# A change to a kernel

A Trainium2 kernel in Tile for eight cores. Each change is traced through the code before it is run; then its result is given, and at the end why.

## The reference

~~~python
import numpy as np
import jax
import jax.numpy as jnp
def _softmax(x, axis=-1):
    return jax.nn.softmax(x, axis=axis)
def _gelu(x):
    return jax.nn.gelu(x, approximate=True)
def _silu(x):
    return jax.nn.silu(x)
def _sigmoid(x):
    return jax.nn.sigmoid(x)
def _layernorm(x, axis=-1, eps=1e-5):
    m = jnp.mean(x, axis=axis, keepdims=True)
    v = jnp.var(x, axis=axis, keepdims=True)
    return (x - m) / jnp.sqrt(v + eps)
def _scatter_add(tgt, idx, src, axis=0):
    return tgt.at[idx].add(src)
def _segment_sum(src, seg, n):
    return jax.ops.segment_sum(src, seg, n)
kernel_name = 'mk_conv_preact_d2_conv_nchw512_fcde54'
def setup_float32(seed: int = 0):
    np.random.seed(seed)
    _w = jnp.asarray
    def _rec_inputs():
        import jax
        import jax.numpy as jnp
        _gk = jax.random.key(0)
        x = -0.0002928 + 1 * jax.random.normal(jax.random.fold_in(_gk, 1), (8, 512, 32, 32), jnp.float32)
        return x
    x = _rec_inputs()
    def _L0_conv_setup():
        import jax, jax.numpy as jnp
        import numpy as np
        N_GROUPS = 32
        N_HEADS = 8
        GN_EPS = 1e-05
        key = jax.random.key(0)
        k1, k2, k3 = jax.random.split(key, 3)
        B, C, H, W = (8, 512, 32, 32)
        x = jax.random.normal(k1, (B, C, H, W), dtype=jnp.float32)
        gn_w = jnp.ones((C,), dtype=jnp.float32)
        gn_b = jnp.zeros((C,), dtype=jnp.float32)
        qkv_w = jax.random.normal(k2, (3 * C, C), dtype=jnp.float32) * 0.02
        qkv_b = jnp.zeros((3 * C,), dtype=jnp.float32)
        proj_w = jax.random.normal(k3, (C, C), dtype=jnp.float32) * 0.02
        proj_b = jnp.zeros((C,), dtype=jnp.float32)
        return {'x': x, 'gn_w': gn_w, 'gn_b': gn_b, 'qkv_w': qkv_w, 'qkv_b': qkv_b, 'proj_w': proj_w, 'proj_b': proj_b}
    _L0_conv_all = _L0_conv_setup()
    _L0_conv_in = {k: v for k, v in _L0_conv_all.items() if k in ('gn_w', 'gn_b', 'qkv_w', 'qkv_b', 'proj_w', 'proj_b', )}
    del _L0_conv_all
    def _L1_conv_setup():
        import jax, jax.numpy as jnp
        import numpy as np
        B, C, H, W = (4, 512, 32, 32)
        HEADS = 8
        EPS = 1e-05
        key = jax.random.key(0)
        ks = jax.random.split(key, 9)
        s = 1.0 / np.sqrt(C)
        return {'x': jax.random.normal(ks[0], (B, C, H, W), dtype=jnp.float32), 'w_q': jax.random.normal(ks[1], (C, C), dtype=jnp.float32) * s, 'w_k': jax.random.normal(ks[2], (C, C), dtype=jnp.float32) * s, 'w_v': jax.random.normal(ks[3], (C, C), dtype=jnp.float32) * s, 'w_head': jax.random.normal(ks[4], (HEADS, HEADS), dtype=jnp.float32) * (1.0 / np.sqrt(HEADS)), 'in_gamma': jnp.ones((HEADS,), dtype=jnp.float32) + 0.1 * jax.random.normal(ks[5], (HEADS,), dtype=jnp.float32), 'in_beta': 0.1 * jax.random.normal(ks[6], (HEADS,), dtype=jnp.float32), 'w_proj': jax.random.normal(ks[7], (C, C), dtype=jnp.float32) * s, 'b_proj': 0.02 * jax.random.normal(ks[8], (C,), dtype=jnp.float32)}
    _L1_conv_all = _L1_conv_setup()
    _L1_conv_in = {k: v for k, v in _L1_conv_all.items() if k in ('w_q', 'w_k', 'w_v', 'w_head', 'in_gamma', 'in_beta', 'w_proj', 'b_proj', )}
    del _L1_conv_all
    return {
        "x": x,
        "L0_conv_gn_w": _L0_conv_in["gn_w"],
        "L0_conv_gn_b": _L0_conv_in["gn_b"],
        "L0_conv_qkv_w": _L0_conv_in["qkv_w"],
        "L0_conv_qkv_b": _L0_conv_in["qkv_b"],
        "L0_conv_proj_w": _L0_conv_in["proj_w"],
        "L0_conv_proj_b": _L0_conv_in["proj_b"],
        "L1_conv_w_q": _L1_conv_in["w_q"],
        "L1_conv_w_k": _L1_conv_in["w_k"],
        "L1_conv_w_v": _L1_conv_in["w_v"],
        "L1_conv_w_head": _L1_conv_in["w_head"],
        "L1_conv_in_gamma": _L1_conv_in["in_gamma"],
        "L1_conv_in_beta": _L1_conv_in["in_beta"],
        "L1_conv_w_proj": _L1_conv_in["w_proj"],
        "L1_conv_b_proj": _L1_conv_in["b_proj"],
    }
def reference_float32(x, L0_conv_gn_w, L0_conv_gn_b, L0_conv_qkv_w, L0_conv_qkv_b, L0_conv_proj_w, L0_conv_proj_b, L1_conv_w_q, L1_conv_w_k, L1_conv_w_v, L1_conv_w_head, L1_conv_in_gamma, L1_conv_in_beta, L1_conv_w_proj, L1_conv_b_proj):
    import jax
    import jax.numpy as jnp
    def _L0_conv_ref(x, gn_w, gn_b, qkv_w, qkv_b, proj_w, proj_b):
        import jax, jax.numpy as jnp
        import numpy as np
        N_GROUPS = 32
        N_HEADS = 8
        GN_EPS = 1e-05
        b, c, h, w = x.shape
        t = h * w
        xf = x.reshape(b, c, t)
        xg = xf.reshape(b, N_GROUPS, c // N_GROUPS * t)
        mean = jnp.mean(xg, axis=-1, keepdims=True)
        var = jnp.var(xg, axis=-1, keepdims=True)
        normed = ((xg - mean) * jax.lax.rsqrt(var + GN_EPS)).reshape(b, c, t)
        normed = normed * gn_w[None, :, None] + gn_b[None, :, None]
        qkv = jnp.einsum('oc,bct->bot', qkv_w, normed) + qkv_b[None, :, None]
        q, k, v = jnp.split(qkv, 3, axis=1)
        ch = c // N_HEADS
        scale = 1.0 / np.sqrt(np.sqrt(ch)).astype(np.float32)
        q = (q * scale).reshape(b * N_HEADS, ch, t)
        k = (k * scale).reshape(b * N_HEADS, ch, t)
        v = v.reshape(b * N_HEADS, ch, t)
        weight = jnp.einsum('bct,bcs->bts', q, k)
        weight = jax.nn.softmax(weight.astype(jnp.float32), axis=-1).astype(q.dtype)
        a = jnp.einsum('bts,bcs->bct', weight, v).reshape(b, c, t)
        out = jnp.einsum('oc,bct->bot', proj_w, xf + a) + proj_b[None, :, None]
        return out.reshape(b, -1, h, w)
    def _L1_conv_ref(x, w_q, w_k, w_v, w_head, in_gamma, in_beta, w_proj, b_proj):
        import jax, jax.numpy as jnp
        import numpy as np
        B, C, H, W = (4, 512, 32, 32)
        HEADS = 8
        EPS = 1e-05
        b, c, h, w = x.shape
        heads = w_head.shape[0]
        hd = c // heads
        t = h * w
        scale = hd ** (-0.5)
        xf = x.reshape(b, c, t)
        q = jnp.einsum('oc,bct->bot', w_q, xf).reshape(b, heads, hd, t)
        k = jnp.einsum('oc,bct->bot', w_k, xf).reshape(b, heads, hd, t)
        v = jnp.einsum('oc,bct->bot', w_v, xf).reshape(b, heads, hd, t)
        attn = jnp.einsum('bhdq,bhdT->bhqT', q, k) * scale
        attn = jnp.einsum('gh,bhqT->bgqT', w_head, attn)
        attn = jax.nn.softmax(attn, axis=-1)
        mean = jnp.mean(attn, axis=(-2, -1), keepdims=True)
        var = jnp.var(attn, axis=(-2, -1), keepdims=True)
        attn = (attn - mean) / jnp.sqrt(var + EPS)
        attn = attn * in_gamma[None, :, None, None] + in_beta[None, :, None, None]
        out = jnp.einsum('bhqT,bhdT->bhqd', attn, v)
        out = out.reshape(b, t, c)
        out = out @ w_proj.T + b_proj
        return out.transpose(0, 2, 1).reshape(b, c, h, w)
    def _gn(v, G=32, eps=1e-5):
        B_, C_, H_, W_ = v.shape
        g = v.reshape(B_, G, C_ // G, H_, W_)
        m = jnp.mean(g, axis=(2, 3, 4), keepdims=True)
        s = jnp.var(g, axis=(2, 3, 4), keepdims=True)
        return ((g - m) / jnp.sqrt(s + eps)).reshape(v.shape)
    def _ln_c(v, eps=1e-6):
        m = jnp.mean(v, axis=1, keepdims=True)
        s = jnp.var(v, axis=1, keepdims=True)
        return (v - m) / jnp.sqrt(s + eps)
    def _ln_t(v, eps=1e-5):
        m = jnp.mean(v, axis=-1, keepdims=True)
        s = jnp.var(v, axis=-1, keepdims=True)
        return (v - m) / jnp.sqrt(s + eps)
    def _to_tokens(v):
        B_, C_, H_, W_ = v.shape
        return v.reshape(B_, C_, H_ * W_).transpose(0, 2, 1)
    def _from_tokens(t, like):
        B_, C_, H_, W_ = like.shape
        return t.transpose(0, 2, 1).reshape(B_, C_, H_, W_)
    x = x + _L0_conv_ref(_gn(x), L0_conv_gn_w, L0_conv_gn_b, L0_conv_qkv_w, L0_conv_qkv_b, L0_conv_proj_w, L0_conv_proj_b)
    x = x + _L1_conv_ref(_gn(x), L1_conv_w_q, L1_conv_w_k, L1_conv_w_v, L1_conv_w_head, L1_conv_in_gamma, L1_conv_in_beta, L1_conv_w_proj, L1_conv_b_proj)
    return x
def setup_inputs():
    return {k: jnp.asarray(v).astype(jnp.bfloat16) for k, v in setup_float32(0).items()}
def reference(**inputs):
    out = reference_float32(**{k: v.astype(jnp.float32) for k, v in inputs.items()})
    return jax.tree.map(lambda v: v.astype(jnp.bfloat16), out)
~~~

## The kernel

This version passes the check below. Parts that the changes do not touch are left out, as marked.

~~~python
from concourse import bass, mybir
from concourse.libnrt import PhysicalAddress, get_dma_mask_from_physical, logical_to_physical_core_id
F32 = mybir.dt.float32
BF = mybir.dt.bfloat16
ACTF = mybir.ActivationFunctionType
ALU = mybir.AluOpType
AX = mybir.AxisListType
Z_LO = 2.0**-40
Z_HI = 2.0**40
ALL_OK = 128.0 * 128.0
PE = mybir.EngineType.PE
POOL = mybir.EngineType.Pool
P = 128
C = 512
T = 1024
H = 8
D = 64
CT = C // P
TT = T // P
def input_shard_spec():
    return {}
def kernel(tc, ins, outs):
    nc = tc.nc
    out = outs[0]
    x_d = ins["x"].rearrange("b (ct p) h w -> p (b ct) (h w)", p=P)
    const = tc.sbuf_pool(name="const", bufs=1)
    keep = tc.sbuf_pool(name="keep", bufs=1)
    with const as const:
        with keep as keep, tc.manual_schedule(engines={PE}):
            tiles = _body(tc, nc, ins, out, x_d, const, keep)
        _exact(tc, nc, ins, out, x_d, tiles)
def _body(tc, nc, ins, out, x_d, const, keep):
    mm = nc.tensor.matmul
    dve = nc.vector
    act = nc.scalar
    pool = nc.gpsimd
    ps_cm = tc.psum_pool(name="ps", bufs=1)
    psum = ps_cm.__enter__()
    ring = [psum.tile([P, 1024], F32, name=f"ring{i}") for i in range(3)]
    turn = [0]
    def big():
        turn[0] += 1
        return ring[turn[0] % 3]
    def small(shape, dtype=F32, name="small"):
        return psum.tile(shape, dtype, name=name, tag="small", bufs=2)
    l0_cm = tc.sbuf_pool(name="l0", bufs=1)
    l0 = l0_cm.__enter__()
    x_sb = l0.tile([P, CT, T], BF, name="x_sb")
    pid = nc.sync.partition_id()
    for ct in range(CT):
        nc.sync.dma_start(out=x_sb[:, ct, :], in_=x_d[:, bass.ds(pid * CT + ct, 1), :].rearrange("p o t -> p (o t)"))
    qkvT = l0.tile([P, CT, 3 * C], BF, name="qkvT")
    wq = ins["L0_conv_qkv_w"]
    for o, n in ((0, 128), (512, 128), (1024, 512), (640, 384), (128, 384)):
        nc.sync.dma_start_transpose(out=qkvT[:, :, o : o + n], in_=wq[o : o + n, :])
    pjT = l0.tile([P, CT, C], BF, name="pjT")
    nc.sync.dma_start_transpose(out=pjT[:], in_=ins["L0_conv_proj_w"][:, :])
    w1T = []
    for k in ("L1_conv_w_q", "L1_conv_w_k", "L1_conv_w_v", "L1_conv_w_proj"):
        t = keep.tile([P, CT, C], BF, name="T" + k, tag=f"w1T{len(w1T)}")
        nc.sync.dma_start_transpose(out=t[:], in_=ins[k][:, :])
        w1T.append(t)
    cols_raw = const.tile([P, 28], BF, name="cols_raw")
    cols = const.tile([P, 28], F32, name="cols")
    col = {}
    off = 0
    for k, n in (("L0_conv_gn_w", CT), ("L0_conv_gn_b", CT), ("L0_conv_qkv_b", 12), ("L0_conv_proj_b", CT),
                 ("L1_conv_b_proj", CT)):
        nc.scalar.dma_start(out=cols_raw[:, off : off + n], in_=ins[k].rearrange("(n p) -> p n", p=P))
        col[k] = cols[:, off : off + n]
        off += n
    rows_raw = const.tile([P, 2, H], BF, name="rows_raw")
    rows = const.tile([P, 2, H], F32, name="rows")
# ... lines 74 to 78 left out
    wcol_raw = const.tile([P, H], BF, name="wcol_raw")
    for h in range(H):
        src = ins["L1_conv_w_head"][:, h : h + 1].rearrange("g o -> o g").broadcast_to([16, H])
        nc.scalar.dma_start(out=wcol_raw[16 * h : 16 * h + 16, :], in_=src)
    def spin(n, src):
        ps = small([P, 512], name="spin")
        for _ in range(n):
            mm(ps[:], src[:, 0:P], src[:, 0:512], start=True, stop=True)
    gmat = const.tile([P, 8, 16], F32, name="gmat")
    pool.memset(gmat[:], 1.0 / 16.0)
# ... lines 89 to 93 left out
    neg_half = const.tile([P, 4], F32, name="neg_half")
    pool.memset(neg_half[:], -0.5)
    ident = const.tile([P, P], BF, name="ident")
# ... lines 97 to 99 left out
    ones_f = const.tile([P, P], F32, name="ones_f")
    pool.memset(ones_f[:], 1.0)
    ones_b = const.tile([P, 1], BF, name="ones_b")
    pool.memset(ones_b[:], 1.0)
    def rpow(o):
        n = o.shape[-1]
        pool.tensor_tensor(out=o, in0=o, in1=neg_half[:, 0:n], op=ALU.pow)
    def group_sums(mv, ct):
        m, v = mv[:, ct, 0:1], mv[:, ct, 1:2]
        dve.scalar_tensor_tensor(out=v, in0=m, scalar=m, in1=v, op0=ALU.mult, op1=ALU.add)
    def group_mm(mv, ct):
        ps = small([P, 2], name="gn_ps")
        mm(ps[:], gmat2, mv[:, ct, :], start=True, stop=True)
        return ps
    bst = keep.tile([P, CT, 2, 6], F32, name="bst")
    mv0 = keep.tile([P, CT, 2], F32, name="mv0")
    nv0 = keep.tile([P, CT], F32, name="nv0")
    g0 = keep.tile([P, CT], F32, name="g0")
    rr0 = keep.tile([P, CT, 2], F32, name="rr0")
    ab0 = keep.tile([P, CT, 3], F32, name="ab0")
    xn = l0.tile([P, CT, T], BF, name="xn")
    x1 = l0.tile([P, CT, T], BF, name="x1")
# ... lines 122 to 127 left out
        ps = group_mm(mv0, ct)
# ... lines 129 to 148 left out
    dmod = const.tile([P, 16], F32, name="dmod")
    dve.tensor_reduce(out=dmod[:], in_=ident[:].rearrange("p (h q) -> p q h", q=16), axis=AX.X, op=ALU.add)
    wi = const.tile([P, H, 16], BF, name="wi")
    dve.tensor_tensor(out=wi[:], in0=wcol_raw[:].unsqueeze(2).broadcast_to([P, H, 16]),
                      in1=dmod[:].unsqueeze(1).broadcast_to([P, H, 16]), op=ALU.mult)
    evac_rr = [0]
    def copy_any(o, i):
        evac_rr[0] += 1
        if evac_rr[0] % 8 in (1, 4, 6):
            act.copy(out=o, in_=i)
        else:
            dve.tensor_copy(o, i)
    qT = l0.tile([P, CT, T], BF, name="qT")
    kT = l0.tile([P, CT, T], BF, name="kT")
    v1 = l0.tile([P, TT, H, D + 1], BF, name="v1")
    pool.memset(v1[:, :, :, D : D + 1], 1.0)
    def qk_piece(dst, off, hp, th):
        ps = small([P, 512], name="qk_ps")
        o = off + hp
        for ct in range(CT):
            mm(ps[:], qkvT[:, ct, o * P : o * P + P], xn[:, ct, th * 512 : th * 512 + 512],
               start=ct == 0, stop=ct == CT - 1)
        dve.tensor_scalar(out=dst[:, hp, th * 512 : th * 512 + 512], in0=ps[:], scalar1=qkvb[:, o : o + 1],
                          scalar2=None, op0=ALU.add)
    def v_piece(dst, xin, w, woff, tt, eng):
        ps = small([P, 512], name="v_ps")
        for ct in range(CT):
            mm(ps[:], xin[:, ct, tt * P : tt * P + P], w[:, ct, woff : woff + 512],
               start=ct == 0, stop=ct == CT - 1)
        o = dst[:, tt, :, 0:D]
        i = ps[:].rearrange("p (h d) -> p h d", d=D)
        if eng == 0:
            act.copy(out=o, in_=i)
        else:
            dve.tensor_copy(o, i)
    def wave(jobs, xin, evac, between=()):
        pss = [big() for _ in jobs]
        for ct in range(CT):
            for (w, o), ps in zip(jobs, pss):
                for th in range(2):
                    mm(ps[:, th * 512 : th * 512 + 512], w[:, ct, o : o + P], xin[:, ct, th * 512 : th * 512 + 512],
                       start=ct == 0, stop=ct == CT - 1)
            if ct < len(between):
                between[ct]()
        for i, ps in enumerate(pss):
            evac(i, ps)
    def evac_qk0(i, ps):
        dst, o = ((qT, 0), (kT, 4))[i]
        for th in range(2):
            sl = slice(th * 512, th * 512 + 512)
            if i == 0:
                dve.tensor_scalar(out=dst[:, 0, sl], in0=ps[:, sl], scalar1=qkvb[:, o : o + 1], scalar2=None, op0=ALU.add)
            else:
                act.activation(dst[:, 0, sl], ps[:, sl], ACTF.Identity, bias=qkvb[:, o : o + 1], scale=1.0)
    spin(9, x_sb[:, 3, :])
    wave([(qkvT, 0), (qkvT, 512)], xn, evac_qk0)
    a_nat = l0.tile([P, TT, C], BF, name="a_nat")
    rall = keep.tile([P, 2, H, TT], F32, name="rall")
    rall0 = rall[:, 0]
    y0 = l0.tile([P, CT, T], BF, name="y0")
    xp = keep.tile([P, CT, T], BF, name="xp")
    bst1 = keep.tile([P, CT, 2, 6], F32, name="bst1")
    def a_transpose(tb):
        ps = small([P, CT, P], BF, name="at_ps")
        for ct in range(CT):
            nc.tensor.transpose(ps[:, ct, :], a_nat[:, tb, ct * P : ct * P + P], ident[:])
        dve.tensor_tensor(out=y0[:, :, tb * P : tb * P + P], in0=ps[:], in1=x1[:, :, tb * P : tb * P + P], op=ALU.add)
    def proj0(ot, th):
        ps = small([P, 512], name="pj_ps")
        sl = slice(th * 512, th * 512 + 512)
        for ct in range(CT):
            mm(ps[:], pjT[:, ct, ot * P : ot * P + P], y0[:, ct, sl], start=ct == 0, stop=ct == CT - 1)
        dve.scalar_tensor_tensor(out=xp[:, ot, sl], in0=ps[:], scalar=pb0[:, ot : ot + 1], in1=x_sb[:, ot, sl],
                                 op0=ALU.add, op1=ALU.add)
        dve.bn_stats(out=bst1[:, ot, th, :], in_=xp[:, ot, sl])
    fillers = {}
    def add_filler(g, t, fn, *args):
        fillers.setdefault((g, t), []).append(lambda: fn(*args))
    for tt in range(TT):
        add_filler(0, tt // 2, v_piece, v1, xn, qkvT, 2 * C, tt, 1)
    for hp in range(1, 4):
        add_filler(hp - 1, 1, qk_piece, kT, 4, hp, 0)
        add_filler(hp - 1, 2, qk_piece, kT, 4, hp, 1)
        add_filler(hp - 1, 3, qk_piece, qT, 0, hp, 0)
        add_filler(hp + 2, 1, qk_piece, qT, 0, hp, 1)
    for i in range(4):
        add_filler(5 + (i + 1) // 4, (i + 1) % 4, a_transpose, i)
        add_filler(6 + (2 * i + 1) // 4, (2 * i + 1) % 4, proj0, i, 0)
    ep_cm = tc.sbuf_pool(name="ep0", bufs=3)
    ep = ep_cm.__enter__()
    groups = [(qh, hp) for qh in range(2) for hp in range(4)]
    def av0_piece(state, k):
        e, qh, hp = state["e"], state["qh"], state["hp"]
        hh, qb = k // 4, k % 4
        h = 2 * hp + hh
        if qb == 0:
            state["po"] = small([P, 4, D + 1], name="av_ps")
        po = state["po"]
        for t in range(TT):
            mm(po[:, qb, :], e[:, t, hh, qb * P : qb * P + P], v1[:, t, h, :], start=t == 0, stop=t == TT - 1)
        if qb == 3:
            r = rall0[:, h, qh * 4 : qh * 4 + 4]
# ... lines 251 to 254 left out
    for gi, (qh, hp) in enumerate(groups):
        e = ep.tile([P, TT, 2, 512], BF, name="e0")
        for pr2 in range(4):
            pss = [big(), big()]
            for j in range(2):
                t = 2 * pr2 + j
                for hh in range(2):
                    pr = slice(64 * hh, 64 * hh + 64)
                    mm(pss[j][:, hh * 512 : hh * 512 + 512], kT[pr, hp, t * P : t * P + P],
                       qT[pr, hp, qh * 512 : qh * 512 + 512], start=True, stop=True)
                act.activation(e[:, t, :, :].rearrange("p a b -> p (a b)"), pss[j][:], ACTF.Exp, scale=0.125)
            if gi > 0 and (gi > 1 or pr2 > 0):
                for _ in range(2):
                    avq.pop(0)()
            for fn in fillers.get((gi, pr2), ()):
                fn()
        st = dict(e=e, qh=qh, hp=hp)
        avq += [lambda st=st, k=k: av0_piece(st, k) for k in range(TT)]
    for fn in avq:
        fn()
    for tb in range(4, 8):
        a_transpose(tb)
    mv1 = keep.tile([P, CT, 2], F32, name="mv1")
    mr1 = keep.tile([P, CT, 4], F32, name="mr1")
    sx = keep.tile([P, CT], BF, name="sx")
    dsx = keep.tile([P, CT], F32, name="dsx")
# ... lines 281 to 283 left out
    def gn1_head(ot):
        dve.bn_aggr(out=mv1[:, ot, :], in_=bst1[:, ot, :, :])
        group_sums(mv1, ot)
    def gn1_var(ot):
        ps = group_mm(mv1, ot)
        m, r, b, nv = (mr1[:, ot, k : k + 1] for k in range(4))
        dve.tensor_copy(m, ps[:, 0:1])
        dve.scalar_tensor_tensor(out=nv, in0=m, scalar=m, in1=ps[:, 1:2], op0=ALU.mult, op1=ALU.subtract)
        dve.tensor_scalar(out=r, in0=nv, scalar1=-1.0, scalar2=eps, op0=ALU.mult, op1=ALU.add)
        rpow(r)
    def gn1_apply(ot):
        m, r, b, nv = (mr1[:, ot, k : k + 1] for k in range(4))
        dve.scalar_tensor_tensor(out=b, in0=m, scalar=-1.0, in1=r, op0=ALU.mult, op1=ALU.mult)
        if ot % 2:
            dve.tensor_scalar(out=x2[:, ot, :], in0=xp[:, ot, :], scalar1=r, scalar2=b, op0=ALU.mult, op1=ALU.add)
        else:
            act.activation(x2[:, ot, :], xp[:, ot, :], ACTF.Identity, bias=b, scale=r)
    x2 = keep.tile([P, CT, T], BF, name="x2", tag="x2o")
    for ot in range(4):
# ... lines 303 to 310 left out
    spin(2, w1T[0][:, 0, :])
    gn1_apply(2)
    gn1_apply(3)
    ep_cm.__exit__(None, None, None)
    l0_cm.__exit__(None, None, None)
    l1 = l1_cm.__enter__()
    q2 = l1.tile([P, CT, T], BF, name="q2")
    k2 = l1.tile([P, CT, T], BF, name="k2")
    v2 = l1.tile([P, TT, H, D + 1], BF, name="v2")
    pool.memset(v2[:, :, :, D : D + 1], 1.0)
    s_keep = l1.tile([P, 4, 8, T], BF, name="s_keep")
    rall1 = rall[:, 1]
    okm = keep.tile([P, 2 * H * TT], F32, name="okm")
    okc = keep.tile([P, 1], F32, name="okc")
    oks = keep.tile([P, 1], F32, name="oks")
    oka = keep.tile([P, 8], F32, name="oka")
    pool.memset(oka[:], ALL_OK)
    bad = const.tile([P, 1], mybir.dt.int32, name="bad")
    sqall = keep.tile([P, H, 8], F32, name="sqall")
    sp_cm = tc.sbuf_pool(name="sp", bufs=2)
    sp = sp_cm.__enter__()
    sn_cm = tc.sbuf_pool(name="sn", bufs=4)
    sn = sn_cm.__enter__()
    ep1_cm = tc.sbuf_pool(name="ep1", bufs=2)
    ep1 = ep1_cm.__enter__()
    s_of = {}
    nats = {}
    def s_piece(r, hp, th, on_act=False):
        if r not in s_of:
            s_of[r] = s_keep[:, r] if r < 4 else sp.tile([P, 8, T], BF, name="s_tmp")
        if th == 0:
            nats[r, hp] = sn.tile([P, 2, T], BF, name="s_nat")
        nat = nats[r, hp]
        ps = big()
        sl = slice(th * 512, th * 512 + 512)
        for hh in range(2):
            pr = slice(64 * hh, 64 * hh + 64)
            mm(ps[:, hh * 512 : hh * 512 + 512], q2[pr, hp, r::8], k2[pr, hp, sl], start=True, stop=True)
        src = ps[:].rearrange("p (a b) -> p a b", a=2)
        if on_act:
            act.copy(out=nat[:, :, sl], in_=src)
        else:
            dve.tensor_copy(nat[:, :, sl], src)
        if th == 1:
            for hh in range(2):
                h = 2 * hp + hh
                nc.sync.dma_start(out=s_of[r][16 * h : 16 * h + 16, :, :], in_=nat[:, hh, :])
    def w1(*js):
        def evac(i, ps):
            dst, _, j = js[i]
            if dst is q2:
                act.copy(out=dst[:, j, :], in_=ps[:])
            else:
                dve.tensor_copy(dst[:, j, :], ps[:])
        wave([(w1T[w], j * P) for _, w, j in js], x2, evac)
    v2_ps = {}
    def v2_half(tt):
        j = tt % 2
        if j == 0:
            v2_ps[0] = big()
        ps = v2_ps[0]
        for ct in range(CT):
            mm(ps[:, j * 512 : j * 512 + 512], x2[:, ct, tt * P : tt * P + P], w1T[2][:, ct, :],
               start=ct == 0, stop=ct == CT - 1)
        if j == 1:
            o = v2[:, tt - 1 : tt + 1, :, 0:D]
            i = ps[:].rearrange("p (t h d) -> p t h d", t=2, d=D)
            if tt % 4 == 1:
                act.copy(out=o, in_=i)
            else:
                dve.tensor_copy(o, i)
    w1((k2, 1, 0), (q2, 0, 0), (k2, 1, 1))
    w1((q2, 0, 1))
    s_piece(4, 0, 0)
    w1((k2, 1, 2))
    s_piece(4, 0, 1)
    w1((q2, 0, 2))
    s_piece(4, 1, 0)
    w1((k2, 1, 3))
    s_piece(4, 1, 1)
    w1((q2, 0, 3))
    for tt in range(TT):
        s_piece(4 + tt // 4, 2 * (1 - tt // 4) + tt % 4 // 2, tt % 2, tt % 2 == 0)
        v2_half(tt)
    wpT = w1T[3]
    vs = keep.tile([P, H], F32, name="vs")
    def vsum_piece():
        dve.tensor_tensor(out=dsx[:], in0=mv1[:, :, 0], in1=mr1[:, :, 1], op=ALU.mult)
        dve.tensor_tensor(out=dsx[:], in0=dsx[:], in1=mr1[:, :, 2], op=ALU.add)
        dve.tensor_scalar(out=sx[:], in0=dsx[:], scalar1=float(T), scalar2=None, op0=ALU.mult)
        ps = big()
        for hh in range(2):
            for g in range(H):
                for ct in range(CT):
                    mm(ps[64 * hh : 64 * hh + 64, g : g + 1], w1T[2][:, ct, g * D : g * D + D], sx[:, ct : ct + 1],
                       start=ct == 0, stop=ct == CT - 1)
        dve.tensor_copy(vs[:], ps[:, 0:H])
    def residual_bias():
        for ct in range(CT):
            pool.tensor_scalar(out=xp[:, ct, :], in0=xp[:, ct, :], scalar1=pb1[:, ct : ct + 1], scalar2=None, op0=ALU.add)
    o_nat = keep.tile([P, H, 8, D], BF, name="o_nat", tag="x2o")
    def mix_piece(e, r, grp, tp):
        ps = big()
        psv = ps[:].rearrange("p (t g lo hi) -> p t g lo hi", t=2, g=4, hi=8)
        for t in range(2):
            for hi in range(8):
                mm(psv[:, t, :, :, hi], s_of[r][:, hi, (2 * tp + t) * P : (2 * tp + t) * P + P],
                   wi[:, 4 * grp : 4 * grp + 4, :], start=True, stop=True)
        act.activation(e[:, 2 * tp : 2 * tp + 2, :, :].rearrange("p t g q -> p (t g q)"), ps[:], ACTF.Exp, scale=0.125)
    def sq_piece(e, e2, tp, eng):
        s = slice(2 * tp, 2 * tp + 2)
        eng.tensor_tensor(out=e2[:, s], in0=e[:, s], in1=e[:, s], op=ALU.mult)
    def av1(st, g):
        if "po" not in st:
            st["po"] = small([P, 4, D + 2], name="av1_ps")
        for t in range(TT):
            mm(st["po"][:, g, 0 : D + 1], st["e"][:, t, g, :], v2[:, t, 4 * st["grp"] + g, :], start=t == 0, stop=t == TT - 1)
    def sq1(st, gl):
        po = st["po"]
        for g in gl:
            for t in range(TT):
                mm(po[:, g, D + 1 : D + 2], st["e2"][:, t, g, :], ones_b[:], start=t == 0, stop=t == TT - 1)
    def fold1(st):
        po, grp, r = st["po"], st["grp"], st["r"]
        gs = slice(4 * grp, 4 * grp + 4)
        c = (r + 4) % 8
        rr = rall1[:, gs, c]
        dve.reciprocal(out=rr, in_=po[:, :, D])
        if r == 3:
            w = fw[grp]
            dve.tensor_tensor(out=w[:], in0=rr, in1=rr, op=ALU.mult)
            dve.tensor_tensor(out=w[:], in0=w[:], in1=po[:, :, D + 1], op=ALU.mult)
        else:
            dve.tensor_copy(sqall[:, gs, c], po[:, :, D + 1])
        dve.tensor_tensor(out=o_nat[:, gs, r, :], in0=po[:, :, 0:D], in1=rr.unsqueeze(2).broadcast_to([P, 4, D]), op=ALU.mult)
    units = [(r, g) for r in (4, 5, 6, 7) for g in (0, 1)] + [(r, 0) for r in range(4)] + [(r, 1) for r in range(4)]
    s_sched = {}
    s_list = [(5, 2), (5, 3)] + [(r, hp) for r in (0, 6) for hp in range(4)] + [(1, 0), (1, 1)]
    s_list += [(7, hp) for hp in range(4)] + [(1, 2), (1, 3)] + [(r, hp) for r in (2, 3) for hp in range(4)]
    n_of = [3] * 6 + [2, 2, 2, 1, 1]
    for i, n in enumerate(n_of):
        s_sched[i] = [(r, hp, th) for r, hp in s_list[:n] for th in range(2)]
        s_list = s_list[n:]
    fw = [keep.tile([P, 4], F32, name=f"fw{g}") for g in range(2)]
    fp = [keep.tile([P, 4], F32, name=f"fp{g}") for g in range(2)]
    ft = keep.tile([P, 4, 7], F32, name="ft")
    al = [keep.tile([P, 4], F32, name=f"al{g}") for g in range(2)]
    cf = keep.tile([P, 4], F32, name="cf")
    cv = [keep.tile([P, 4], F32, name=f"cv{g}") for g in range(2)]
    oT = keep.tile([P, 4, CT, P], BF, name="oT", tag="w1T0")
    yo = [keep.tile([P, CT, 512], BF, name=f"yo{g}", tag=f"w1T{g + 1}") for g in range(2)]
    def fin_partial(grp):
        gs = slice(4 * grp, 4 * grp + 4)
        dve.tensor_tensor(out=ft[:], in0=rall1[:, gs, 0:7], in1=rall1[:, gs, 0:7], op=ALU.mult)
        dve.tensor_tensor(out=ft[:], in0=ft[:], in1=sqall[:, gs, 0:7], op=ALU.mult)
        dve.tensor_reduce(out=fp[grp][:], in_=ft[:], axis=AX.X, op=ALU.add)
    def fin_stats(grp):
        gs = slice(4 * grp, 4 * grp + 4)
        ps = big()[:, 0:4]
        mm(ps, ones_f[:], fp[grp][:], start=True, stop=False)
        mm(ps, ones_f[:], fw[grp][:], start=False, stop=True)
        dve.tensor_scalar(out=al[grp][:], in0=ps, scalar1=1.0 / (T * T), scalar2=eps - 1.0 / (T * T),
                          op0=ALU.mult, op1=ALU.add)
        rpow(al[grp][:])
        dve.tensor_tensor(out=al[grp][:], in0=al[grp][:], in1=gam[:, gs], op=ALU.mult)
        dve.scalar_tensor_tensor(out=cf[:], in0=al[grp][:], scalar=-1.0 / T, in1=bet[:, gs], op0=ALU.mult, op1=ALU.add)
        dve.tensor_tensor(out=cv[grp][:], in0=cf[:], in1=vs[:, gs], op=ALU.mult)
    tr_ps = {}
    def fin_tr(grp):
        ps = big()[:].bitcast(BF).rearrange("p (g c t) -> p g c t", g=4, c=CT)
        tr_ps[grp] = ps
        for g in range(4):
            on = o_nat[:, 4 * grp + g].rearrange("p r d -> p (r d)")
            for ct in range(CT):
                nc.tensor.transpose(ps[:, g, ct, :], on[:, ct * P : ct * P + P], ident[:])
    def fin_evac(grp):
        for g in range(4):
            a, c = al[grp][:, g : g + 1], cv[grp][:, g : g + 1]
            if g % 2:
                act.activation(oT[:, g], tr_ps[grp][:, g], ACTF.Identity, bias=c, scale=a)
            else:
                dve.tensor_scalar(out=oT[:, g], in0=tr_ps[grp][:, g], scalar1=a, scalar2=c, op0=ALU.mult, op1=ALU.add)
    def fin_proj(grp, ot):
        ps = big()[:, 0:512]
        for ct in range(CT):
            mm(ps, wpT[:, ct, ot * P : ot * P + P], oT[:, :, ct, :], start=ct == 0, stop=ct == CT - 1)
        dve.tensor_tensor(out=yo[grp][:, ot, :], in0=ps, in1=xp[:, ot, grp * 512 : grp * 512 + 512], op=ALU.add)
    def out_view(ot, grp):
        return out[:, ot * P : ot * P + P].rearrange("b p h w -> p b (h w)")[:, :, grp * 512 : grp * 512 + 512]
    def count_ok():
        r = rall[:].rearrange("p a h t -> p (a h t)")
        dve.tensor_scalar(out=okm[:], in0=r, scalar1=Z_LO, scalar2=None, op0=ALU.is_ge)
        dve.scalar_tensor_tensor(out=okm[:], in0=r, scalar=Z_HI, in1=okm[:], op0=ALU.is_le, op1=ALU.mult)
        dve.tensor_reduce(out=okc[:], in_=okm[:], axis=AX.X, op=ALU.add)
    def sum_ok():
        ps = big()[:, 0:1]
        mm(ps, ones_f[:], okc[:], start=True, stop=True)
        dve.tensor_copy(oks[:], ps)
        dve.tensor_copy(oka[:, 0:1], oks[:])
    coll = {}
    def open_coll(grp):
        recv = [s_of[6][:], s_of[7][:]] if grp == 0 else [s_keep[:, 0], s_keep[:, 1]]
        whole = recv if grp == 0 else [s_keep[:, 0:2]]
        if grp:
            whole.append(oka[:])
        cm = tc.collective(replica_groups=[list(range(8))], shared_outs=whole, sems=5, alternate_barrier_sems=True)
        coll[grp] = (cm, cm.__enter__(), recv)
    def send(grp):
        cm, cc, recv = coll[grp]
        def slot(ot, lo, hi):
            return recv[ot // 2].rearrange("p b (a t) -> p b a t", a=2)[:, lo:hi, ot % 2, :]
        for arm in tc.SwitchCoreId([POOL], n=256):
            rank = arm.logical % 8
            base = arm.logical - rank
            phys = [logical_to_physical_core_id(base + r, arm.node_id_4, trn_type="TRN2") for r in range(8)]
            pa = PhysicalAddress.from_phys(phys[0], node_id=arm.node_id_4)
            if rank:
                mask = get_dma_mask_from_physical(arm.pa.phys, phys[0])
                for ot in range(4):
                    cc.remote_dma(slot(ot, rank, rank + 1).rearrange("p b t -> p (b t)"), yo[grp][:, ot],
                                  remote_sem=cc.sems[ot], pid=pa.pnc, routing_id=pa.rid, dma_engine_mask=mask)
                if grp:
                    cc.remote_dma(oka[:, rank : rank + 1], oks[:], remote_sem=cc.sems[4], pid=pa.pnc,
                                  routing_id=pa.rid, dma_engine_mask=mask)
            else:
                total = sum(bin(get_dma_mask_from_physical(ph, phys[0])).count("1") for ph in phys[1:])
                cc.wait_entry_barrier(synchronizes=recv)
                for ot in range(4):
                    cc.wait_inc(cc.sems[ot], total, acquire=[slot(ot, 1, 8)])
                if grp:
                    cc.wait_inc(cc.sems[4], total, acquire=[oka[:]])
        cm.__exit__(None, None, None)
        for ot in range(4):
            nc.sync.dma_start(out=out_view(ot, grp)[:, 0, :], in_=yo[grp][:, ot])
        for ot in range(4):
            eng = nc.scalar if grp else nc.sync
            eng.dma_start(out=out_view(ot, grp)[:, 1:8], in_=slot(ot, 1, 8))
    extra = {(1, 0): [residual_bias], (1, 3): [vsum_piece], (12, 2): [lambda: fin_partial(0)],
             (13, 0): [lambda: fin_stats(0)], (13, 1): [lambda: fin_tr(0)], (13, 2): [lambda: fin_evac(0)],
             (13, 3): [lambda: fin_proj(0, 0)], (14, 0): [lambda: fin_proj(0, 1), lambda: open_coll(0)],
             (14, 1): [lambda: fin_proj(0, 2)], (14, 2): [lambda: fin_proj(0, 3), lambda: send(0)],
             (15, 1): [lambda: open_coll(1)]}
    prev = None
    fold = []
    for i, (r, grp) in enumerate(units):
        e = ep1.tile([P, TT, 4, P], BF, name="e1")
        e2 = ep1.tile([P, TT, 4, P], BF, name="e2")
        ss = list(s_sched.get(i, []))
        for tp in range(4):
            mix_piece(e, r, grp, tp)
            if len(ss) >= 2 * (4 - tp) or (tp < 3 and ss):
                s_piece(*ss.pop(0), on_act=False)
                s_piece(*ss.pop(0), on_act=tp % 2 == 0)
            if tp == 0 and fold:
                fold1(fold.pop())
            if tp > 0:
                sq_piece(e, e2, tp - 1, pool if tp % 2 == 1 and i < 8 else dve)
            elif prev is not None:
                sq_piece(prev["e"], prev["e2"], 3, dve)
            if prev is not None:
                av1(prev, tp)
            if prev is not None and tp >= 2:
                sq1(prev, (2 * tp - 4, 2 * tp - 3))
            if tp == 3 and i == 12:
                fold1(prev)
            for fn in extra.get((i, tp), ()):
                fn()
        assert not ss
        if prev is not None and i != 12:
            fold.append(prev)
        prev = dict(e=e, e2=e2, r=r, grp=grp)
    fold1(fold.pop())
    fin_partial(1)
    sq_piece(prev["e"], prev["e2"], 3, dve)
    for g in range(4):
        av1(prev, g)
    sq1(prev, (0, 1, 2, 3))
    fold1(prev)
    fin_stats(1)
    fin_tr(1)
# ... lines 591 to 604 left out
    ps_cm.__exit__(None, None, None)
    return dict(bad=bad, ident=ident, gmat=gmat2, half=neg_half, ones=ones_f, gnw=gnw, gnb=gnb, qkvb=qkvb, pb0=pb0, pb1=pb1,
                gam=gam, bet=bet)
def _exact(tc, nc, ins, out, x_d, k):
    mm = nc.tensor.matmul
    dve = nc.vector
    act = nc.scalar
    pool = nc.gpsimd
    eps = 1e-5
    flag = nc.values_load(k["bad"][0:1, 0:1], min_val=0, max_val=1)
    with tc.sbuf_pool(name="ex1", bufs=1) as s1, tc.sbuf_pool(name="ex2", bufs=2) as s2, tc.psum_pool(name="exp", bufs=2) as pp:
        with tc.If(flag != 0):
            wT = {}
            for name, n in (("L0_conv_qkv_w", 12), ("L0_conv_proj_w", 4), ("L1_conv_w_q", 4), ("L1_conv_w_k", 4),
                            ("L1_conv_w_v", 4), ("L1_conv_w_proj", 4)):
                wT[name] = s1.tile([P, CT, n * P], BF, name="e" + name)
# ... lines 621 to 623 left out
            wh_raw = s1.tile([P, CT, H], BF, name="wh_raw")
            wh = s1.tile([P, CT, H], F32, name="wh")
            for h in range(H):
                src = ins["L1_conv_w_head"][:, h : h + 1].rearrange("g o -> o g").broadcast_to([64, H])
                nc.sync.dma_start(out=wh_raw[64 * (h % 2) : 64 * (h % 2) + 64, h // 2, :], in_=src)
            dve.tensor_copy(wh[:], wh_raw[:])
            with tc.For_i(0, 8, 1) as b:
                _exact_batch(nc, out, x_d, k, b, s1, s2, pp, wT, wh, mm, dve, act, pool, eps)
def _exact_batch(nc, out, x_d, k, b, s1, s2, pp, wT, wh, mm, dve, act, pool, eps):
    ident = k["ident"]
    def wide():
        return pp.tile([P, 1024], F32, name="xw", tag="xw", bufs=2)
    def bank(shape, dtype=F32):
        return pp.tile(shape, dtype, name="xb", tag="xb", bufs=3)
    def vec(name, n=CT):
        return s1.tile([P, n], F32, name=name)
    def norm_stats(src, name):
        st = s1.tile([P, CT, 2, 6], F32, name=name + "s")
        mv = s1.tile([P, CT, 2], F32, name=name + "m")
        for ct in range(CT):
            for j in range(2):
                dve.bn_stats(out=st[:, ct, j, :], in_=src[:, ct, j * 512 : j * 512 + 512])
            dve.bn_aggr(out=mv[:, ct, :], in_=st[:, ct, :, :])
        sq, g, v, r, mr = vec(name + "q"), s1.tile([P, CT, 2], F32, name=name + "g"), vec(name + "v"), vec(name + "r"), vec(name + "x")
        dve.tensor_tensor(out=sq[:], in0=mv[:, :, 0], in1=mv[:, :, 0], op=ALU.mult)
        dve.tensor_tensor(out=mv[:, :, 1], in0=mv[:, :, 1], in1=sq[:], op=ALU.add)
        ps = bank([P, 2 * CT])
        mm(ps[:], k["gmat"], mv[:].rearrange("p a b -> p (a b)"), start=True, stop=True)
        dve.tensor_copy(g[:].rearrange("p a b -> p (a b)"), ps[:])
        dve.tensor_tensor(out=v[:], in0=g[:, :, 0], in1=g[:, :, 0], op=ALU.mult)
# ... lines 654 to 656 left out
        dve.tensor_tensor(out=mr[:], in0=g[:, :, 0], in1=r[:], op=ALU.mult)
        return v, r, mr
    def apply(dst, src, scale, shift, op):
        for ct in range(CT):
            dve.tensor_scalar(out=dst[:, ct, :], in0=src[:, ct, :], scalar1=scale[:, ct : ct + 1],
                              scalar2=shift[:, ct : ct + 1], op0=ALU.mult, op1=op)
    def linear(dst, w, off, src, bias):
        for o in range(CT):
            ps = wide()
            for th in range(2):
                for ct in range(CT):
                    mm(ps[:, th * 512 : th * 512 + 512], w[:, ct, off + o * P : off + o * P + P],
                       src[:, ct, th * 512 : th * 512 + 512], start=ct == 0, stop=ct == CT - 1)
            if bias is None:
                act.copy(out=dst[:, o, :], in_=ps[:])
            else:
                dve.tensor_scalar(out=dst[:, o, :], in0=ps[:], scalar1=bias[:, o : o + 1], scalar2=None, op0=ALU.add)
    def values(dst, w, off, src):
        for tt in range(TT):
            ps = bank([P, 512])
            for ct in range(CT):
                mm(ps[:], src[:, ct, tt * P : tt * P + P], w[:, ct, off : off + 512], start=ct == 0, stop=ct == CT - 1)
            act.copy(out=dst[:, tt, :], in_=ps[:])
    def softmax(ps, sq=None):
        mx = s2.tile([P, 4], F32, name="mx")
        e = s2.tile([P, T], BF, name="xe")
        dve.tensor_reduce(out=mx[:, 0:1], in_=ps[:], axis=AX.X, op=ALU.max)
        dve.tensor_scalar(out=mx[:, 1:2], in0=mx[:, 0:1], scalar1=-0.125, scalar2=None, op0=ALU.mult)
        act.activation(e[:], ps[:], ACTF.Exp, bias=mx[:, 1:2], scale=0.125)
        dve.tensor_reduce(out=mx[:, 2:3], in_=e[:], axis=AX.X, op=ALU.add)
        dve.reciprocal(out=mx[:, 3:4], in_=mx[:, 2:3])
        dve.tensor_scalar(out=e[:], in0=e[:], scalar1=mx[:, 3:4], scalar2=None, op0=ALU.mult)
        if sq is not None:
            e2 = s2.tile([P, T], F32, name="xe2")
            dve.tensor_tensor(out=e2[:], in0=e[:], in1=e[:], op=ALU.mult)
            dve.tensor_reduce(out=sq, in_=e2[:], axis=AX.X, op=ALU.add)
        return e
    def attend(e, v, h, dst):
        ps = bank([P, TT, P], BF)
        for t in range(TT):
            nc.tensor.transpose(ps[:, t, :], e[:, t * P : t * P + P], ident[:])
        et = s2.tile([P, TT, P], BF, name="xet")
        dve.tensor_copy(et[:], ps[:])
        po = bank([P, D])
        for t in range(TT):
            mm(po[:], et[:, t, :], v[:, t, h * D : h * D + D], start=t == 0, stop=t == TT - 1)
        act.copy(out=dst, in_=po[:])
    def act4(name):
        return s1.tile([P, CT, T], BF, name=name)
    xs, xn, q, kk, nat, y, xp = (act4("x" + n) for n in ("s", "n", "q", "k", "a", "y", "p"))
    v = s1.tile([P, TT, C], BF, name="xv")
    qg = act4("xqg")
# ... lines 709 to 723 left out
    values(v, w, 2 * C, xn)
    an = nat[:].rearrange("p c (t d) -> p (c t) d", d=C)
    for h in range(H):
        pr = slice(64 * (h % 2), 64 * (h % 2) + 64)
        for qb in range(TT):
            ps = wide()
            for th in range(2):
                mm(ps[:, th * 512 : th * 512 + 512], q[pr, h // 2, qb * P : qb * P + P],
                   kk[pr, h // 2, th * 512 : th * 512 + 512], start=True, stop=True)
            attend(softmax(ps), v, h, an[:, qb, h * D : h * D + D])
    dve.tensor_tensor(out=t2[:], in0=mr[:], in1=k["qkvb"][:, 8:12], op=ALU.subtract)
    apply(xn, xs, r, t2, ALU.subtract)
    for tb in range(TT):
        ps = bank([P, CT, P], BF)
        for ct in range(CT):
            nc.tensor.transpose(ps[:, ct, :], an[:, tb, ct * P : ct * P + P], ident[:])
# ... lines 740 to 749 left out
    ones = s1.tile([P, 1], BF, name="xone")
    pool.memset(ones[:], 1.0)
    ps = bank([P, H])
    for hh in range(2):
# ... lines 754 to 757 left out
    on = nat[:].rearrange("p c (g f) -> p (c g) f", f=512)
    sq = s1.tile([P, H, 8], F32, name="xsq")
# ... lines 760 to 771 left out
    ps = bank([P, H])
# ... lines 773 to 780 left out
        ps = bank([P, CT, P], BF)
# ... lines 782 to 791 left out
~~~

## The check

Each version is built for the chip and then run in the instruction-level simulator with its race detector on. The run must end, and the outputs must be finite and agree with the reference within bounds. A version can fail by a data race, a semaphore race, a deadlock, NaN or inf, wrong values, a read of memory that it has not written, or a refusal by the build. The simulator fills memory that was never written with NaN and refuses most reads of bytes that still belong to an earlier tile. Tile gives a tile its slot at its first write; tiles of one tag take their slots in the order in which the code first writes them, while other ready work may be reordered; a deadlock over slots is found when the kernel is built.

## Change 1, to the kernel above

~~~diff
--- before.py
+++ after.py
@@ -39,8 +39,11 @@
     ring = [psum.tile([P, 1024], F32, name=f"ring{i}") for i in range(3)]
     turn = [0]
     def big():
+        turn[0] += 2 + turn[0] % 2
+        return ring[turn[0] // 2 % 3]
+    def bank():
         turn[0] += 1
-        return ring[turn[0] % 3]
+        return ring[turn[0] // 2 % 3][:, turn[0] % 2 * 512 : turn[0] % 2 * 512 + 512]
     def small(shape, dtype=F32, name="small"):
         return psum.tile(shape, dtype, name=name, tag="small", bufs=2)
     l0_cm = tc.sbuf_pool(name="l0", bufs=1)
@@ -335,22 +338,22 @@
     ep1 = ep1_cm.__enter__()
     s_of = {}
     nats = {}
-    def s_piece(r, hp, th, on_act=False):
+    def s_piece(r, hp, th, on="va"):
         if r not in s_of:
             s_of[r] = s_keep[:, r] if r < 4 else sp.tile([P, 8, T], BF, name="s_tmp")
         if th == 0:
             nats[r, hp] = sn.tile([P, 2, T], BF, name="s_nat")
         nat = nats[r, hp]
-        ps = big()
+        pss = [bank(), bank()]
         sl = slice(th * 512, th * 512 + 512)
         for hh in range(2):
             pr = slice(64 * hh, 64 * hh + 64)
-            mm(ps[:, hh * 512 : hh * 512 + 512], q2[pr, hp, r::8], k2[pr, hp, sl], start=True, stop=True)
-        src = ps[:].rearrange("p (a b) -> p a b", a=2)
-        if on_act:
-            act.copy(out=nat[:, :, sl], in_=src)
-        else:
-            dve.tensor_copy(nat[:, :, sl], src)
+            mm(pss[hh], q2[pr, hp, r::8], k2[pr, hp, sl], start=True, stop=True)
+        for hh in range(2):
+            if on[hh] == "a":
+                act.copy(out=nat[:, hh, sl], in_=pss[hh])
+            else:
+                dve.tensor_copy(nat[:, hh, sl], pss[hh])
         if th == 1:
             for hh in range(2):
                 h = 2 * hp + hh
@@ -390,7 +393,7 @@
     s_piece(4, 1, 1)
     w1((q2, 0, 3))
     for tt in range(TT):
-        s_piece(4 + tt // 4, 2 * (1 - tt // 4) + tt % 4 // 2, tt % 2, tt % 2 == 0)
+        s_piece(4 + tt // 4, 2 * (1 - tt // 4) + tt % 4 // 2, tt % 2)
         v2_half(tt)
     wpT = w1T[3]
     vs = keep.tile([P, H], F32, name="vs")
@@ -409,14 +412,12 @@
         for ct in range(CT):
             pool.tensor_scalar(out=xp[:, ct, :], in0=xp[:, ct, :], scalar1=pb1[:, ct : ct + 1], scalar2=None, op0=ALU.add)
     o_nat = keep.tile([P, H, 8, D], BF, name="o_nat", tag="x2o")
-    def mix_piece(e, r, grp, tp):
-        ps = big()
-        psv = ps[:].rearrange("p (t g lo hi) -> p t g lo hi", t=2, g=4, hi=8)
-        for t in range(2):
-            for hi in range(8):
-                mm(psv[:, t, :, :, hi], s_of[r][:, hi, (2 * tp + t) * P : (2 * tp + t) * P + P],
-                   wi[:, 4 * grp : 4 * grp + 4, :], start=True, stop=True)
-        act.activation(e[:, 2 * tp : 2 * tp + 2, :, :].rearrange("p t g q -> p (t g q)"), ps[:], ACTF.Exp, scale=0.125)
+    def mix_piece(e, r, grp, t):
+        ps = bank()
+        psv = ps.rearrange("p (g lo hi) -> p g lo hi", g=4, hi=8)
+        for hi in range(8):
+            mm(psv[:, :, :, hi], s_of[r][:, hi, t * P : t * P + P], wi[:, 4 * grp : 4 * grp + 4, :], start=True, stop=True)
+        act.activation(e[:, t, :, :].rearrange("p g q -> p (g q)"), ps, ACTF.Exp, scale=0.125)
     def sq_piece(e, e2, tp, eng):
         s = slice(2 * tp, 2 * tp + 2)
         eng.tensor_tensor(out=e2[:, s], in0=e[:, s], in1=e[:, s], op=ALU.mult)
@@ -545,7 +546,7 @@
         for ot in range(4):
             eng = nc.scalar if grp else nc.sync
             eng.dma_start(out=out_view(ot, grp)[:, 1:8], in_=slot(ot, 1, 8))
-    extra = {(1, 0): [residual_bias], (1, 3): [vsum_piece], (12, 2): [lambda: fin_partial(0)],
+    extra = {(8, 3): [residual_bias], (10, 3): [vsum_piece], (12, 2): [lambda: fin_partial(0)],
              (13, 0): [lambda: fin_stats(0)], (13, 1): [lambda: fin_tr(0)], (13, 2): [lambda: fin_evac(0)],
              (13, 3): [lambda: fin_proj(0, 0)], (14, 0): [lambda: fin_proj(0, 1), lambda: open_coll(0)],
              (14, 1): [lambda: fin_proj(0, 2)], (14, 2): [lambda: fin_proj(0, 3), lambda: send(0)],
@@ -557,10 +558,11 @@
         e2 = ep1.tile([P, TT, 4, P], BF, name="e2")
         ss = list(s_sched.get(i, []))
         for tp in range(4):
-            mix_piece(e, r, grp, tp)
+            mix_piece(e, r, grp, 2 * tp)
             if len(ss) >= 2 * (4 - tp) or (tp < 3 and ss):
-                s_piece(*ss.pop(0), on_act=False)
-                s_piece(*ss.pop(0), on_act=tp % 2 == 0)
+                s_piece(*ss.pop(0))
+                s_piece(*ss.pop(0))
+            mix_piece(e, r, grp, 2 * tp + 1)
             if tp == 0 and fold:
                 fold1(fold.pop())
             if tp > 0:
~~~

### Trace

1. The hunks in order.
 - Ring hunk: `big()` and a new `bank()` share `turn[0]`, now counted in half tiles. They touch the three `ring` tiles, each [128, 1024] F32, 4 KiB per partition, two PSUM banks.
 - `s_piece`: one `big()` becomes two `bank()` slices with one evacuation each. `on_act` becomes a two-letter string.
 - `v2` loop: the fourth argument of `s_piece` is dropped.
 - `mix_piece`: one key block `t` per call, one bank, an exp over 512 columns.
 - `extra`: `residual_bias` moves from (1, 0) to (8, 3), `vsum_piece` from (1, 3) to (10, 3).
 - Unit loop: two `mix_piece` calls per `tp`, with the `s_piece` pair between them.

2. The counter by hand. From 0, `big()` adds 2 + 0 and gives turn 2, `ring[1]`; then 4, `ring[2]`; then 6, `ring[0]`. From an odd turn, 3 for instance, it adds 3 and gives 6, `ring[0]`. So `big()` always leaves an even turn 2k and owns both halves of `ring[k % 3]`.
 `bank()` adds 1: from 2k it gives 2k+1, whose `// 2` is still k and whose parity is 1. That is `ring[k % 3][:, 512:1024]`, the second half of the tile that `big()` has just handed out. The next `bank()` gives 2k+2, the first half of the following ring tile.
 Consequently the first `bank()` after a `big()` always aliases that `big()`'s upper bank. Harm follows only if the big tile is still live in program order at that point, since dependency tracking orders the accesses but does not keep the data. Every `big()` user must be checked for liveness.

3. `wave`. `pss = [big() for _ in jobs]` takes up to three consecutive even turns, three distinct tiles, and evacuates them before returning; no `bank()` lies inside. An odd starting turn would skip a tile but still give three distinct ones. The attention loop of layer 0 takes `[big(), big()]` and reads both within the same `pr2`; its fillers use `small`. These close.

4. `s_piece` itself. Each matmul writes [128, 512] F32, 2 KiB, exactly one bank, as the Trainium skill's PSUM page requires of one matmul output. Row halves `pr` at partitions 0 and 64 of `q2` and `k2` are the row tiles; that page warns that different row tiles must not write one bank together. With `hh` = 0 and 1 the banks are different: turn 2k+1 is the upper half of tile k, turn 2k+2 the lower half of tile k+1. From an odd turn the two are the two halves of one tile, still two banks.
 `on="va"` sends `hh` 0 to the vector engine and `hh` 1 to the scalar engine, both reading PSUM F32 and writing bf16 SBUF, which is legal. `nat[:, hh, sl]` is [128, 512] against [128, 512]. All of `nat` is written over `th` 0 and 1 before the DMAs. The dropped positional argument leaves no caller passing a bool.

5. `v2_half`: does `v2_ps[0]` survive? At tt = 0, `big()` gives turn 2k and the matmuls write columns 0:512. At tt = 1 `s_piece` runs first: its first `bank()` is columns 512:1024 of that same tile, its second is the next tile's lower half. The lower half with tt = 0's values is untouched. Then `v2_half(1)` writes `ps[:, 512:1024]` with `start=ct == 0`, after the vector copy out of that bank as a tracked write-after-read. The evacuation then reads both halves, both correct. The aliasing costs only a wait here. Same at tt = 7.

6. `mix_piece`. `psv` is "p (g lo hi)" with 4·16·8 = 512, and `hi` is the stride-1 inner index as before, so element order in `e[:, t]` agrees with the former `(t g q)`. Eight matmuls with `start=True` fill disjoint columns of one bank; no accumulation follows, so clearing the written bits does no harm. Calls cover t = 0..7 over `tp` 0..3. `sq_piece(e, e2, tp - 1, ...)` at `tp` reads blocks 2tp-2 and 2tp-1, both written by the end of the previous `tp`. `s_of[r]` has to be filled by then: the schedule of `s_piece` across units is unchanged.

7. Moved extras. `residual_bias` at (8, 3) changes `xp`; its next printed reader is `fin_proj(0, 0)` at (13, 3). `vsum_piece` at (10, 3) writes `vs`, first read in `fin_stats(0)` at (13, 0). It reads `w1T[2]`; `yo[1]` takes tag `w1T2` only at the group-1 projection, later. It evacuates its `big()` at once. Order is kept.

8. `fin_stats` and `fin_proj` take `big()` slices and read them in the same call, so the next `bank()` only waits. `fin_tr` differs: it stores `tr_ps[grp] = ps`, and `fin_evac` reads it in a later trip. For group 0 these are `(13, 1)` and `(13, 2)` in `extra`.
 Trip i = 13, tp = 1: extras run last, `fin_tr(0)` calls `big()`, turn becomes 2k. The view is 2048 bf16 "(g c t)"; g = 0, 1 fill F32 columns 0:512, g = 2, 3 fill 512:1024.
 Trip i = 13, tp = 2: `mix_piece(e, r, grp, 4)` runs first. `bank()` gives 2k+1: `ring[k % 3][:, 512:1024]`, the bank holding g = 2, 3. Its eight `start=True` matmuls overwrite all 512 columns. `s_sched` has entries only for i = 0..10, so no `s_piece` intervenes. `mix_piece(..., 5)` takes 2k+2, the next tile. Only then do the extras call `fin_evac(0)`.
 In the code before the change the two calls between were one `big()`, a different ring tile, so `tr_ps` survived. Now it does not. Does anything rescue g = 2, 3? `fin_evac` is traced after the overwrite, and dependencies follow the traced order, so the reads see the mixed scores.

9. What the clobbered reads return. `fin_evac` reads F32 scores as bf16 pairs. The high halves are plausible score values; the low halves are the low 16 mantissa bits taken as a bf16 sign, exponent and fraction. `wi` has eight nonzero entries per column, so each score sums eight bf16 products of different exponents, and those low bits are spread widely. An exponent field of all ones, inf or NaN, comes about once in some hundreds of values; there are 128 × 512 = 65,536 low halves. Many others are of order 1e30 and up.
 They pass through `act.activation(oT[:, g]...)` and `dve.tensor_scalar` into `oT[:, 2]` and `oT[:, 3]`, then `fin_proj(0, ot)` contracts over partitions, so one NaN poisons its whole token column in `yo[0]`, which goes to `out`. Nothing in the printed `count_ok` looks at `yo`; it tests `rall`, which is unaffected, so the fallback is not triggered by this.

10. Group 1. `fin_tr(1)` comes after the unit loop, where no `mix_piece` follows; its evacuation is in lines 591 to 604, left out, so nothing is claimed about it.

11. Weighing. No race is indicated: all aliasing is within tracked tiles. No new slot or semaphore cycle appears. The certain fault is the first `bank()` after `fin_tr(0)` destroying half of `tr_ps[0]` before `fin_evac(0)`. It shows as garbage of huge range with many inf and NaN patterns in the output, so non-finite values are forecast ahead of merely wrong finite ones.

Verdict before the run: it produces NaN or inf (chance of passing: 4 in 100).

### Result

The version produced NaN or inf.

~~~text
concourse.bass_interp.WorkerFailure: Worker process crashed during simulation: 1 (exit code 1), 2 (exit code 1), 3 (exit code 1), 4 (exit code 1), 5 (exit code 1), 6 (exit code 1), 7 (exit code 1), 8 (exit code 1)
Worker 1 raised bass_rust.NonfiniteError: ring1_106 has 96 nan elements, 0.146484375%
(The other workers' errors are in this exception's `raised`, and on stderr.)
~~~

## Trying a fix

Step 8 found it. 96 of 65,536 is 0.146484375%, the size of one [128, 512] bf16 read of `tr_ps[0]`, so `fin_evac` met the NaN. The printed calls put `fin_tr(0)` at turn 398, `ring[1]`. Correcting `bank()` mends every pairing with `big()`.

~~~diff
--- before.py
+++ after.py
@@ -44,5 +44,5 @@
     def bank():
         turn[0] += 1
-        return ring[turn[0] // 2 % 3][:, turn[0] % 2 * 512 : turn[0] % 2 * 512 + 512]
+        return ring[(turn[0] + 1) // 2 % 3][:, (turn[0] + 1) % 2 * 512 : (turn[0] + 1) % 2 * 512 + 512]
     def small(shape, dtype=F32, name="small"):
         return psum.tile(shape, dtype, name=name, tag="small", bufs=2)
~~~

After `big()` at turn 2k, two `bank()` calls now take the lower and upper halves of tile k+1, and the next `big()` takes tile k+2. The two `mix_piece` calls before `fin_evac(0)` therefore leave `tr_ps[0]` whole, and `v2_half` keeps its tile too. Each `s_piece` pair still uses two banks. No memory is added. The residual risk is a hidden fault in the moved extras or the left-out lines, and it looks small. Chance of passing: 91 in 100.

The patched version passed the check.

The run confirms that keeping `bank()` off the tile that `big()` last gave out is enough, with the moved extras in place; the patched version was not run on a chip. The patch cures the fault and gives up neither a split evacuation nor a half-tile exp. The turn of 398 holds only if no left-out line before `fin_tr(0)` calls `big()` or `bank()`. No other printed place needs mending.

## Why change 1 failed

The rule comes from the code: a part of a tile that holds values for a later call must not be handed out again and written before that call has read it. The upper half of `tr_ps[0]` is such a part; the upper half of `v2_ps[0]` in step 5 held nothing yet.

Before the change one `big()` stood between `fin_tr(0)` and `fin_evac(0)`, and it took another of the three ring tiles.

On a chip the failing version's overwrite happens too, since a `start=True` matmul replaces the data (the Trainium skill's PSUM page), so half of group 0's transposes would be wrong (not run).

The trace in hindsight. Steps 2 and 8 decided it, and both hold: the counter gives the upper half of the tile just handed out, and `fin_tr(0)` keeps its tile over one trip.

Recounted: `s_sched` holds 11 entries, i = 0..10. The low halves for g = 2 and 3 together are 65,536, of which each read sees 32,768. At one exponent field of all ones in 256 values, that is about 128 inf and NaN patterns in a read, of the same order as the 96 NaN in the message.

The run stopped at the read of the ring tile, so the poisoned `yo[0]` and `out` of step 9 were never reached. Step 10 left group 1 open because its lines are not printed; the patched version passed with those lines unchanged. The harmless alias in step 5 is also gone in the patched version.

To carry over. When a whole-tile allocator and a half-tile allocator share one rotating counter, compute what the small one returns right after the large one, then check every large tile whose read comes in a later call, as `tr_ps` does here.
